# A change to a kernel

A Trainium2 kernel in raw Bass. Each change is traced through the code before it is run; then its result is given, and at the end why.

## The inputs

The reference program's inputs, by name, type and shape:

~~~text
L0_attn_x: float32 [4, 512, 128]
L0_attn_norm_w: float32 [128]
L0_attn_Wq: float32 [128, 128]
L0_attn_Wk: float32 [128, 128]
L0_attn_Wv: float32 [128, 128]
L0_attn_Wbeta: float32 [8, 128]
L0_attn_bbeta: float32 [8]
L0_attn_Wig: float32 [8, 128]
L0_attn_big: float32 [8]
L0_attn_Wog: float32 [8, 128]
L0_attn_bog: float32 [8]
L0_attn_Wout: float32 [128, 128]
L0_attn_bout: float32 [128]
L0_ffn_weight: float32 [128, 128]
L0_ffn_aux_weight1: float32 [128, 128]
L0_ffn_aux_weight2: float32 [128, 128]
L0_ffn_bias: float32 [128]
L1_attn_weight: float32 [2048, 128]
L1_ffn_router_w: float32 [128, 8]
L1_ffn_router_b: float32 [8]
L1_ffn_w1: float32 [8, 128, 512]
L1_ffn_b1: float32 [8, 512]
L1_ffn_w2: float32 [8, 512, 128]
L1_ffn_b2: float32 [8, 128]
L1_ffn_game_emb: float32 [8, 128]
L2_attn_w_qkv: float32 [128, 384]
L2_attn_wo: float32 [128, 128]
L2_attn_lambda_q1: float32 [8]
L2_attn_lambda_q2: float32 [8]
L2_attn_lambda_k1: float32 [8]
L2_attn_lambda_k2: float32 [8]
L2_attn_norm_w: float32 [16, 8]
L2_ffn_router_w: float32 [8, 128]
L2_ffn_w1: float32 [8, 128, 512]
L2_ffn_w2: float32 [8, 512, 128]
L3_attn_Wq: float32 [128, 128]
L3_attn_Wk: float32 [128, 128]
L3_attn_Wv: float32 [128, 128]
L3_attn_norm_w: float32 [8, 16]
L3_attn_Wo: float32 [128, 128]
L3_attn_bo: float32 [128]
L3_attn_diff_weight: float32 []
L3_ffn_gate_w: float32 [128, 8]
L3_ffn_w1: float32 [8, 128, 64]
L3_ffn_w2: float32 [8, 64, 128]
L3_ffn_w3: float32 [8, 128, 64]
~~~

## The kernel

This version passes the check below. Parts that the changes do not touch are left out, as marked.

~~~python
from contextlib import ExitStack
import numpy as np
import concourse.bass as bass
from concourse import mybir
F32 = mybir.dt.float32
I32 = mybir.dt.int32
U32 = mybir.dt.uint32
BF16 = mybir.dt.bfloat16
ALU = mybir.AluOpType
ACT = mybir.ActivationFunctionType
AX = mybir.AxisListType.X
P = 128
B, L, C = 4, 512, 128
NT = B * L // P
# ... lines 15 to 20 left out
NH0, DH0 = 8, 16
# ... lines 22 to 28 left out
        self.sem = ctx.enter_context(nc.semaphore(name))
# ... lines 30 to 37 left out
class Chain:
    def __init__(self, eng, signal, base=0):
        self.eng, self.counted, self.base, self.n = eng, signal, base, 0
    def link(self, ins):
        self.n += 1
        ins.then_inc(self.counted.sem, 1)
        self.eng.wait_ge(self.counted.sem, self.counted.at(self.base + self.n))
def constants():
    r = np.arange(P)
    c = {"ident": np.eye(P, dtype=np.float32)}
    c["upto"] = (r[:, None] <= r[None, :]).astype(np.float32)
    c["after"] = (r[:, None] > r[None, :]).astype(np.float32)
# ... lines 50 to 55 stand in the diff
    cos = np.tile(np.cos(ang), (1, 2 * 2 * NH0)).astype(np.float32)
    sin = np.tile(np.concatenate([-np.sin(ang), np.sin(ang)], axis=1), (1, 2 * NH0)).astype(np.float32)
    c["cos"] = cos.reshape(TB, P, 256).transpose(1, 0, 2).reshape(P, -1)
    c["sin"] = sin.reshape(TB, P, 256).transpose(1, 0, 2).reshape(P, -1)
    c["prefer"] = np.tile((E - np.arange(E)).astype(np.float32), (P, 1))
    for k, n in SLOT_TILES.items():
        m = k * NT
        cols = [128.0 * np.arange(16), (np.arange(E)[None, :] < np.arange(E)[:, None]).reshape(-1), np.arange(P),
                1.0 + np.arange(m)]
        per_row = [r[:, None], (m + 1 + np.arange(n))[None, :] * P + r[:, None]]
        c[f"fixed{k}"] = np.concatenate([everywhere(np.concatenate(cols))] + per_row + [everywhere(np.arange(n))],
                                        axis=1).astype(np.float32)
    for kind, dv, group in ((2, 8, 2), (3, 16, 1)):
        sel = np.zeros((P, group, 4, dv + 1), np.float32)
        for q in range(group):
            for j in range(4):
                at = 32 * j + 16 * q
                sel[at:at + dv + 1, q, j] = np.eye(dv + 1, dtype=np.float32)
        c[f"sel{kind}"] = sel.reshape(P, group * 4 * (dv + 1))
    return c
def build(nc, a, out, upto=12, start=0):
    with ExitStack() as ctx:
# ... lines 78 to 83 left out
        k.load()
# ... lines 85 to 88 left out
class Kernel:
    def __init__(self, nc, ctx, a, out):
# ... lines 91 to 94 left out
        sb = self.sb
# ... lines 96 to 99 left out
        self.identb = sb("identb", [P, P], BF16)
# ... lines 101 to 103 left out
        self.psum = ctx.enter_context(nc.psum_tensor("psum", [P, 8, 512], F32))
        self.banks = [self.psum[:, i, :] for i in range(8)]
# ... lines 106 to 109 left out
        names = "fresh stats moments variance root shift rows rows_act turned ready".split()
        self.norm = {n: self.semaphore_of(f"norm_{n}") for n in names}
    def sb(self, name, shape, dt=F32, ctx=None):
        return (ctx or self.ctx).enter_context(self.nc.sbuf_tensor(name, shape, dt))
# ... lines 114 to 116 left out
    def dram(self, name, shape):
        if name not in self.drams:
            self.drams[name] = self.nc.dram_tensor(name, shape, F32).ap()
        return self.drams[name]
    def semaphore_of(self, name):
        if name not in self.named:
            self.named[name] = Signal(self.nc, self.ctx, name)
        return self.named[name]
    def load(self):
        nc, a = self.nc, self.a
        loaded = [self.semaphore_of(f"loaded{b}") for b in range(B)]
        consts = self.semaphore_of("loaded_consts")
        with nc.Block() as block:
            @block.sync
            def _(sp):
                for b in range(B):
                    sp.dma_start(self.X[:, b * TB:(b + 1) * TB, :], a["x"][:, b * TB:(b + 1) * TB, :]
                                 ).then_inc(loaded[b].sem, 16)
                sp.dma_start(self.ident[:], a["ident"]).then_inc(consts.sem, 16)
                sp.dma_start(self.prefer[:], a["prefer"]).then_inc(consts.sem, 16)
            @block.scalar
            def _(act):
                act.preload_act_table(ACT.Sqrt)
            @block.vector
            def _(dve):
                for b in range(B):
                    dve.wait_ge(loaded[b].sem, 16)
                    self.moments(dve, b)
                dve.wait_ge(consts.sem, 32)
                dve.tensor_copy(self.identb[:], self.ident[:])
                self.spread_of(dve)
        self.moments_passed()
    def store(self):
        stored = self.semaphore_of("stored")
        with self.nc.Block() as block:
            @block.sync
            def _(sp):
                sp.dma_start(self.out, self.X[:]).then_inc(stored.sem, 16)
                sp.wait_ge(stored.sem, 16)
    def moments(self, dve, b):
        S = self.norm
# ... lines 158 to 163 left out
        S = self.norm
# ... lines 165 to 169 left out
        S = self.norm
# ... lines 171 to 179 left out
    def norm_rows(self, dve):
        S, rs = self.norm, self.rs
# ... lines 182 to 184 left out
        for b in range(B):
            for t in range(b * TB, (b + 1) * TB - (1 if b else 0)):
                ins = dve.tensor_scalar(self.N[:, t, :], self.X[:, t, :], self.mv[:, t, 0:1], rs[:, 2, t:t + 1],
                                        ALU.subtract, ALU.mult)
# ... lines 189 to 194 left out
    def norm_last_row(self, act, b):
        S, rs = self.norm, self.rs
        act.wait_ge(S["shift"].sem, S["shift"].at(1))
        t = (b + 1) * TB - 1
        act.activation(self.N[:, t, :], self.X[:, t, :], ACT.Identity, bias=rs[:, 3, t:t + 1], scale=rs[:, 2, t:t + 1]
                       ).then_inc(S["rows_act"].sem, 1)
    def norm_take(self, act, b):
        S = self.norm
# ... lines 203 to 211 left out
        S = self.norm
# ... lines 213 to 217 left out
        S = self.norm
# ... lines 219 to 224 left out
        S = self.norm
# ... lines 226 to 230 left out
    def ffn0(self):
        nc, a = self.nc, self.a
        wload = self.semaphore_of("ffn0_weights")
# ... lines 234 to 244 left out
        folded = self.semaphore_of("ffn0_folded")
        folds = self.semaphore_of("ffn0_folds")
        lin = self.semaphore_of("ffn0_linear")
        biased = self.semaphore_of("ffn0_biased")
        tanhed = self.semaphore_of("ffn0_tanh")
        w, banks, X = self.f0w, self.banks, self.X
        fresh = self.norm["fresh"]
        with nc.Block() as block:
# ... lines 253 to 255 left out
            def _(pe):
                def linear(b):
                    self.norm_ready(pe, b)
                    for j in range(TB):
                        t = b * TB + j
                        last = pe.matmul(banks[b][:, j * P:(j + 1) * P], self.nT[:, t * P:(t + 1) * P],
                                         self.f0wc[:], start=True, stop=True)
                    last.then_inc(lin.sem, 1)
                self.norm_turn(pe, 0)
                self.norm_turn(pe, 1)
                if first:
                    pe.wait_ge(wload.sem, 32)
                    pe.matmul(banks[4][:, 0:P], w[:, 1, :], w[:, 0, :], start=True, stop=True).then_inc(folded.sem, 1)
                    pe.wait_ge(folds.sem, 1)
                    pe.matmul(banks[5][:, 0:P], self.f0wt[:], w[:, 2, :], start=True, stop=True).then_inc(folded.sem, 1)
                    pe.wait_ge(folds.sem, 2)
                for b in range(B):
                    linear(b)
                    if b + 2 < B:
                        self.norm_turn(pe, b + 2)
            @block.vector
            def _(dve):
                self.norm_rows(dve)
                if first:
                    dve.wait_ge(folded.sem, 1)
                    dve.tensor_copy(self.f0wt[:], banks[4][:, 0:P]).then_inc(folds.sem, 1)
                    dve.wait_ge(folded.sem, 2)
                    dve.tensor_copy(self.f0wc[:], banks[5][:, 0:P]).then_inc(folds.sem, 1)
                for b in range(B):
                    dve.wait_ge(lin.sem, lin.at(b + 1))
                    dve.tensor_tensor(y[:, b * TB:(b + 1) * TB, :], banks[b][:].rearrange("p (t c) -> p t c", t=TB),
                                      self.f0bias[:].unsqueeze(1).broadcast_to([P, TB, P]),
                                      ALU.add).then_inc(biased.sem, 1)
                for b in range(B):
                    dve.wait_ge(tanhed.sem, tanhed.at(b + 1))
                    s = slice(b * TB, (b + 1) * TB)
                    dve.scalar_tensor_tensor(out=X[:, s, :], in0=y[:, s, :], scalar=0.5, in1=X[:, s, :],
                                             op0=ALU.mult, op1=ALU.add).then_inc(fresh.sem, 1)
                    if b:
                        dve.wait_ge(fresh.sem, fresh.at(b))
                        self.moments(dve, b - 1)
                dve.wait_ge(fresh.sem, fresh.at(B))
                self.moments(dve, B - 1)
                self.spread_of(dve)
            @block.scalar
            def _(act):
                self.norm_columns(act)
                act.preload_act_table(ACT.Tanh)
                for b in range(B):
                    act.wait_ge(biased.sem, biased.at(b + 1))
                    s = slice(b * TB, (b + 1) * TB)
                    act.activation(y[:, s, :], y[:, s, :], ACT.Tanh).then_inc(tanhed.sem, 1)
                act.preload_act_table(ACT.Sqrt)
# ... lines 309 to 316 left out
    def gla(self):
        nc, a, X, nT, banks, psum = self.nc, self.a, self.X, self.nT, self.banks, self.psum
        stage = ExitStack()
        def sb(name, shape, dt=F32):
            return self.sb(f"g_{name}", shape, dt, stage)
        W3 = 3 * C
        NG = 3 * NH0
        WA = sb("WA", [P, W3 + NG])
        NWC = sb("NWC", [P, 1])
        GB = sb("GB", [P, NG])
        WO = sb("WO", [P, C])
        BO = sb("BO", [P, C])
        COS = sb("COS", [P, TB * 2 * C])
        SIN = sb("SIN", [P, TB * 2 * C])
        UPTO = sb("UPTO", [P, P])
        AFTER = sb("AFTER", [P, P])
        FUT = sb("FUT", [P, L])
        FUTB = sb("FUTB", [P, L], BF16)
# ... lines 335 to 343 stand in the diff
        EM = sb("EM", [P, NT, NH0])
        GV = sb("GV", [P, NT, NH0])
# ... lines 346 to 357 stand in the diff
        A = sb("A", [P, 2, NH0 * P])
        Y1 = sb("Y1", [P, C])
        Y2 = sb("Y2", [P, C])
        YO = sb("YO", [P, 2, C])
        YT = sb("YT", [P, 2, C])
        UM = sb("UM", [P, C])
        M = sb("M", [P, B, C])
# ... lines 365 to 384 stand in the diff
                    self.norm_turn(pe, b)
                pe.wait_ge(S["weighted"].sem, 1)
                for t in range(NT):
                    self.norm_ready(pe, t // TB)
                    last = pe.matmul(banks[0][:, t * NG:(t + 1) * NG], nT[:, t * P:(t + 1) * P], WA[:, W3:W3 + NG],
                                     start=True, stop=True)
# ... lines 391 to 398 stand in the diff
                act.preload_act_table(ACT.Exp)
                act.wait_ge(S["logs"].sem, 1)
# ... lines 401 to 408 stand in the diff
                                          ACT.Exp)
                last.then_inc(S["sumexp"].sem, 1)
            @block.vector
            def _(dve):
# ... lines 413 to 419 stand in the diff
                dve.tensor_scalar(WA[:], WA[:], NWC[:, 0:1], None, ALU.mult).then_inc(S["weighted"].sem, 1)
                self.norm_rows_done(dve, B - 1)
                dve.tensor_tensor(X[:], X[:], BO[:].unsqueeze(1).broadcast_to([P, NT, C]), ALU.add)
                dve.wait_ge(S["gates"].sem, 1)
                z, az, neg = Z[:, 0], Z[:, 1], Z[:, 2]
                ch.link(dve.tensor_tensor(z, banks[0][:, 0:NT * NG].rearrange("p (t g) -> p t g", g=NG),
                                          GB[:].unsqueeze(1).broadcast_to([P, NT, NG]), ALU.add))
                ch.link(dve.tensor_scalar(neg, z, -1.0, None, ALU.mult))
# ... lines 428 to 436 stand in the diff
                                          ALU.mult))
                dve.tensor_reduce(MD[:], Z[:, 0, :, 0:NH0], AX, ALU.add)
        class Item:
            def __init__(self, c, b, off=0, first=False, last=False):
                k, self.b = (b + off) // B, (b + off) % B
                self.real = not (first and b + off < 0) and not (last and b + off >= B)
# ... lines 443 to 447 left out
        def need(eng, name, it, done):
            if not (isinstance(it.n, int) and it.n + done <= 0):
                eng.wait_ge(S[name].sem, it.n + S[name].at(done))
# ... lines 451 to 453 left out
            with eng.Fori(1, TB - 1) as c:
                for b in range(B):
                    step(c, b, False, False)
            for b in range(B):
                step(TB - 1, b, False, True)
        def per_head(ap, it, w):
# ... lines 460 to 477 stand in the diff
                    if new.real:
                        stage_tile(new)
                    if nxt.real:
                        spread(nxt)
                for b in range(3):
                    stage_tile(Item(0, b))
                spread(Item(0, 0))
                drive(pool, step)
            @block.tensor
            def _(pe):
                def early(it):
                    need(pe, "tile", it, 1)
# ... lines 490 to 504 stand in the diff
                    need(pe, "qkTc", it, 0)
                    for s in range(2):
                        last = pe.transpose(banks[3][:, s * P:(s + 1) * P], QK[:, it.b, s * P:(s + 1) * P], self.ident[:])
                    last.then_inc(S["qkT"].sem, 1)
                def sim(it):
# ... lines 510 to 518 stand in the diff
                    pe.matmul(banks[6][:, 2 * C:3 * C], QK[:, it.b, C:2 * C], VE[:, it.b, :], start=True, stop=True)
                    pe.matmul(banks[6][:, C:2 * C], QKT[:, it.p, 0:P], M[:, it.b, :], start=True, stop=True)
                    need(pe, "attn", it, 1)
                    for h in range(NH0):
                        s = slice(h * DH0, (h + 1) * DH0)
                        last = pe.matmul(banks[6][:, s], A[:, it.p, h * P:(h + 1) * P], VG[:, it.b, s],
                                         start=True, stop=True)
                    last.then_inc(S["mixed"].sem, 1)
                def turn_out(it):
                    need(pe, "yo", it, 1)
                    need(pe, "x", it, 0)
                    pe.transpose(banks[7][:, P:2 * P], YO[:, it.p, :], self.ident[:]).then_inc(S["yT"].sem, 1)
                def out(it):
                    need(pe, "yTc", it, 1)
                    pe.matmul(banks[7][:, 0:C], YT[:, it.p, :], WO[:], start=True, stop=True).then_inc(S["outp"].sem, 1)
                def step(c, b, first, last):
                    old, now, nxt, new = (Item(c, b, off, first, last) for off in (-1, 0, 1, 2))
                    sim(now)
                    if old.real:
                        turn_out(old)
                    if nxt.real:
                        turn(nxt)
                    if new.real:
                        early(new)
# ... lines 543 to 548 stand in the diff
                drive(pe, step)
                turn_out(end)
                out(end)
            @block.scalar
            def _(act):
                act.preload_act_table(ACT.Exp)
# ... lines 555 to 562 stand in the diff
                def take_y(it):
                    need(act, "yT", it, 1)
                    act.activation(YT[:, it.p, :], banks[7][:, P:2 * P], ACT.Copy).then_inc(S["yTc"].sem, 1)
                def step(c, b, first, last):
                    old, nxt, new = (Item(c, b, off, first, last) for off in (-1, 1, 2))
                    if old.real:
# ... lines 569 to 571 left out
                    if new.real:
                        decay(new)
                decay(Item(0, 0))
                decay(Item(0, 1))
# ... lines 576 to 580 left out
            def _(dve):
                def early(it):
                    need(dve, "proj", it, 1)
                    need(dve, "rot", it, 0)
                    qk = banks[0][:, 0:2 * C].rearrange("p (g i d) -> p g i d", i=2, d=DH0 // 2)
                    t2 = T2[:].rearrange("p (g i d) -> p g i d", i=2, d=DH0 // 2)
                    angles = bass.ds(it.angles, 2 * C)
                    sin = SIN[:, angles].rearrange("p (g i d) -> p g i d", i=2, d=DH0 // 2)
# ... lines 589 to 592 left out
                    v = banks[0][:, 2 * C:W3].rearrange("p (h d) -> p h d", h=NH0)
                    dve.tensor_tensor(VG[:, it.b].rearrange("p (h d) -> p h d", h=NH0), v, per_head(GV, it, DH0),
                                      ALU.mult)
                    dve.tensor_tensor(VE[:, it.b].rearrange("p (h d) -> p h d", h=NH0), v, per_head(GE, it, DH0),
                                      ALU.mult).then_inc(S["vv"].sem, 1)
                    need(dve, "rope", it, 1)
                    dve.tensor_tensor(QK[:, it.b, :], T1[:], T2[:], ALU.add).then_inc(S["rot"].sem, 1)
                def decayed(it):
                    need(dve, "sim", it, 1)
                    need(dve, "decay", it, 1)
                    dve.tensor_tensor(A[:, it.p, :], psum[:, 4:6, :].rearrange("p a n -> p (a n)"), D[:, it.b, :],
                                      ALU.mult).then_inc(S["attn"].sem, 1)
                def gated(it):
                    need(dve, "mixed", it, 1)
                    need(dve, "state", it, 0)
                    need(dve, "yo", it, 0)
                    ch = Chain(dve, S["ystep"], it.n * 2)
                    y1, y2 = Y1[:].rearrange("p (h d) -> p h d", h=NH0), Y2[:].rearrange("p (h d) -> p h d", h=NH0)
                    dve.tensor_tensor(UM[:], banks[6][:, 2 * C:3 * C], BM[:], ALU.mult)
                    ch.link(dve.tensor_tensor(y1, banks[6][:, C:2 * C].rearrange("p (h d) -> p h d", h=NH0),
                                              per_head(EF, it, DH0), ALU.mult))
                    ch.link(dve.tensor_tensor(Y2[:], banks[6][:, 0:C], Y1[:], ALU.add))
                    dve.tensor_tensor(YO[:, it.p].rearrange("p (h d) -> p h d", h=NH0), y2,
                                      per_head(SG[:, :, NH0:2 * NH0], it, DH0), ALU.mult).then_inc(S["yo"].sem, 1)
                    dve.scalar_tensor_tensor(out=M[:, it.b, :], in0=M[:, it.b, :], scalar=MD[:, bass.ds(it.tile, 1)],
                                             in1=UM[:], op0=ALU.mult, op1=ALU.add).then_inc(S["state"].sem, 1)
                def residual(it):
                    need(dve, "outp", it, 1)
                    xt = X[:, bass.ds(it.tile, 1)].rearrange("p o c -> p (o c)")
# ... lines 622 to 633 left out
                def summed(it):
                    need(dve, "x", it, 1)
# ... lines 636 to 646 left out
    def route(self, weights, counted, loaded, sync):
        nc, nT, rt, cw = self.nc, self.nT, self.rt, self.cw
        names = "scored step shifted powered".split()
        S = {n: self.semaphore_of(f"route_{n}") for n in names}
        steps_seen = []
        s3 = [P, NT, E]
        def over(col):
            return col.unsqueeze(2).broadcast_to(s3)
        with nc.Block() as block:
# ... lines 656 to 658 left out
            def _(pool):
                for s in counted:
                    if not s.start:
                        s.credit(pool)
            @block.tensor
            def _(pe):
                def scores(b):
                    self.norm_ready(pe, b)
                    for t in range(b * TB, (b + 1) * TB):
                        last = pe.matmul(self.banks[0][:, t * E:(t + 1) * E], nT[:, t * P:(t + 1) * P], weights,
                                         start=True, stop=True)
                    last.then_inc(S["scored"].sem, 1)
                self.norm_turn(pe, 0)
                self.norm_turn(pe, 1)
                pe.wait_ge(loaded.sem, 48)
                for b in range(B):
                    scores(b)
                    if b + 2 < B:
                        self.norm_turn(pe, b + 2)
            @block.scalar
            def _(act):
                self.norm_columns(act)
                act.preload_act_table(ACT.Exp)
                act.wait_ge(S["shifted"].sem, S["shifted"].at(1))
                act.activation(rt[:, 1], rt[:, 0], ACT.Exp).then_inc(S["powered"].sem, 1)
            @block.vector
            def _(dve):
                ch = Chain(dve, S["step"])
                logits = self.banks[0][:, 0:NT * E].rearrange("p (t e) -> p t e", e=E)
                v, e, best, tie, first = rt[:, 0], rt[:, 1], rt[:, 2], rt[:, 3], rt[:, 4]
                def best_of(values, into):
# ... lines 690 to 692 left out
                    ch.link(dve.tensor_tensor(tie, tie, self.prefer[:].unsqueeze(1).broadcast_to(s3), ALU.mult))
# ... lines 694 to 698 left out
                dve.tensor_tensor(v, logits, over(best[:, :, 1]), ALU.subtract).then_inc(S["shifted"].sem, 1)
# ... lines 700 to 714 left out
    def moe(self, kind):
        nc, a, X, N, nT, rt, banks = self.nc, self.a, self.X, self.N, self.nT, self.rt, self.banks
        one, K = kind == 1, kind
# ... lines 718 to 721 left out
        def sb(name, shape, dt=F32):
            return self.scratch(f"m_{name}", shape, dt, stage)
        router = sb("router", [P, E])
        fixed = sb("fixed", [P, FIXED[kind]])
        UPTO = sb("UPTO", [P, P])
# ... lines 727 to 741 left out
        PSUM = sb("PSUM", [P, M])
# ... lines 743 to 760 left out
        aux = [(router[:], f"router{kind}"), (fixed[:], f"fixed{kind}"), (UPTO[:], "upto")]
# ... lines 762 to 772 left out
        small = self.semaphore_of("moe_small")
        rows_dram = self.dram("rows", ((1 + NT) * P, C))
        y_dram = self.dram(f"y{kind}", ((1 + M + R) * P, C))
        def load(sp):
            for dst, name in aux:
                sp.dma_start(dst, a[name]).then_inc(small.sem, 16)
        fresh = self.norm["fresh"]
        names = ("chosen ranked placed spread inverted indexed experts tabled turned xt up gelu "
                 "down y chosen_t bias bias_t added mixed weighed").split()
        S = {n: self.semaphore_of(f"moe_{n}") for n in names}
        S |= {n: self.semaphore_of(f"route_{n}") for n in ("scored", "step", "shifted", "powered")}
        stored = self.semaphore_of("moe_stored")
        resident = self.semaphore_of("moe_resident")
        gathered = [self.semaphore_of(f"moe_gathered{i}") for i in range(AHEAD)]
        scattered = [self.semaphore_of(f"moe_scattered{i}") for i in range(3)]
        weights = [self.semaphore_of(f"moe_weights{i}") for i in range(DEEP)]
        back = [self.semaphore_of(f"moe_back{b}") for b in range(B)]
        w = a[f"w_{kind}"]
        at = 0
# ... lines 792 to 797 left out
        with nc.Block() as block:
            @block.sync
            def _(sp):
                load(sp)
# ... lines 802 to 810 left out
                for r in range(R):
# ... lines 812 to 814 left out
                    sp.dma_start(W[:, r % DEEP, :], w[bass.ds(e, 1), :, 0:HI].rearrange("e p n -> p (e n)")
# ... lines 816 to 825 left out
            def _(pool):
                def gather(r):
                    if r >= AHEAD:
                        pool.wait_ge(S["turned"].sem, S["turned"].at(r - AHEAD + 1))
                    pool.indirect_dma_start(XG[:, r % AHEAD, :], None, rows_dram,
                                            bass.IndirectOffsetOnAxis(ap=ROWS[:, 0, r:r + 1].bitcast(U32), axis=0)
                                            ).then_inc(gathered[r % AHEAD].sem, 16)
                def scatter(r):
                    pool.wait_ge(S["y"].sem, S["y"].at(r + 1))
                    pool.indirect_dma_start(y_dram, bass.IndirectOffsetOnAxis(ap=ROWS[:, 1, r:r + 1].bitcast(U32), axis=0),
                                            Y[:, r % 3, :], None).then_inc(scattered[r % 3].sem, 16)
                pool.wait_ge(stored.sem, stored.at(16 * (B + 1)))
                pool.wait_ge(S["indexed"].sem, S["indexed"].at(1))
                for r in range(AHEAD):
                    gather(r)
                for r in range(R):
                    scatter(r)
                    if r + AHEAD < R:
                        gather(r + AHEAD)
            @block.tensor
            def _(pe):
# ... lines 847 to 860 left out
                def down(r):
# ... lines 862 to 868 left out
                    for it in range(IT):
                        last = pe.matmul(banks[4 + r % 2][:, 0:P], H[:, r % 2, it * P:(it + 1) * P], DOWN[:, bass.ds(e, 1), it * P:(it + 1) * P].rearrange("p e n -> p (e n)"),
                                         start=(it == 0), stop=(it == IT - 1))
                    last.then_inc(S["down"].sem, 1)
                def bias(b):
# ... lines 874 to 877 left out
                    pe.matmul(banks[6 + b % 2], OHT[:], b2[:, b * L:(b + 1) * L], start=True, stop=True
                              ).then_inc(S["bias"].sem, 1)
# ... lines 880 to 897 left out
                if one:
                    pe.matmul(banks[7][:, 0:P], OH[:].rearrange("p e m -> p (e m)"), self.identb[:],
# ... lines 900 to 909 left out
                for r in range(R):
# ... lines 911 to 915 left out
                    if one and r in (2, 3, 6, 7):
                        bias((2, 3, 6, 7).index(r))
            @block.scalar
            def _(act):
                best = rt[:, 2]
                self.norm_columns(act)
                if not one:
                    act.preload_act_table(ACT.Exp)
                    act.wait_ge(S["shifted"].sem, S["shifted"].at(1))
                    act.activation(rt[:, 1], rt[:, 0], ACT.Exp)
                    act.activation(best[:, :, 1], best[:, :, 0], ACT.Exp).then_inc(S["powered"].sem, 1)
# ... lines 927 to 953 left out
            def _(dve):
# ... lines 955 to 985 left out
                if not one:
                    dve.tensor_tensor(best[:, :, 0], CS[:, 1], CS[:, 0], ALU.subtract)
                    dve.tensor_tensor(v, logits, over(CS[:, 0]), ALU.subtract).then_inc(S["shifted"].sem, 1)
# ... lines 989 to 1016 left out
                dve.tensor_scalar(RHS[:, :, 1, :], EQ[:], const["row"], None, ALU.mult).then_inc(S["placed"].sem, 1)
# ... lines 1018 to 1066 left out
                def add_bias(b):
                    t = slice(b * TB, (b + 1) * TB)
                    dve.wait_ge(S["bias"].sem, S["bias"].at(b + 1))
# ... lines 1070 to 1133 left out
    def ffn3(self):
        nc, a, X, nT, cw, banks = self.nc, self.a, self.X, self.nT, self.cw, self.banks
        rload = self.semaphore_of("f3_weights")
# ... lines 1137 to 1152 left out
        S = {n: self.semaphore_of(f"f3_{n}") for n in names}
# ... lines 1154 to 1169 left out
        with nc.Block() as block:
            @block.gpsimd
            def _(pool):
                def stage_tile(t, p, first):
                    if not first:
                        pool.wait_ge(S["proj"].sem, t + S["proj"].at(-1))
                    pool.tensor_copy(n_[:, p, :], nT[:, bass.ds(t * P, P)]).then_inc(S["tile"].sem, 1)
                for t in range(2):
                    stage_tile(t, t, True)
                with pool.Fori(1, M) as i:
                    for p in range(2):
                        stage_tile(i * 2 + p, p, False)
            @block.tensor
            def _(pe):
                def project(t, p, first=False):
# ... lines 1185 to 1189 left out
                    last.then_inc(S["proj"].sem, 1)
# ... lines 1191 to 1213 left out
            def _(act):
                act.preload_act_table(ACT.Tanh)
                def tanh(t, p):
                    act.wait_ge(S["z"].sem, t + S["z"].at(1))
                    act.activation(th[:, p, :], z[:, p, 0, :], ACT.Tanh, scale=0.5).then_inc(S["tanh"].sem, 1)
                def step(t, p, last=0):
                    if last < 2:
                        tanh(t + 1, 1 - p)
                    act.wait_ge(S["turned"].sem, t + S["turned"].at(1))
                    act.activation(hT[:, p, :], banks[4 + p], ACT.Copy).then_inc(S["hT"].sem, 1)
                tanh(0, 0)
                drive(act, step)
                act.preload_act_table(ACT.Sqrt)
            @block.vector
            def _(dve):
                def hidden(t, p, first=False):
                    dve.wait_ge(S["proj"].sem, t + S["proj"].at(1))
# ... lines 1231 to 1266 left out
    def diff_attention(self, kind):
        nc, a, X, N, nT, psum, banks = self.nc, self.a, self.X, self.N, self.nT, self.psum, self.banks
# ... lines 1269 to 1283 left out
        def sb(name, shape, dt=F32):
            return self.sb(f"{name}_{kind}", shape, dt, stage)
# ... lines 1286 to 1323 left out
        S = {n: self.semaphore_of(f"at_{n}") for n in names}
        aload = self.semaphore_of("at_load")
        written = [self.semaphore_of(f"da_written{s}") for s in range(2)]
        stacked = [self.semaphore_of(f"da_stacked{h}") for h in range(4)]
        filled = self.semaphore_of("da_filled")
        zeroed = self.semaphore_of("da_zeroed")
        fixed = self.semaphore_of("da_fixed")
        def load(sp):
            for dst, name in aux:
                sp.dma_start(dst, a[name]).then_inc(aload.sem, 16)
            sp.wait_ge(filled.sem, filled.at(1))
            for b in range(B):
                for s in range(2):
                    sp.dma_start(scratch[s, b, FIRST:].rearrange("c p t -> p c t"),
                                 FIX[:, s].unsqueeze(1).broadcast_to([P, 8 - FIRST, L])).then_inc(fixed.sem, 16)
# ... lines 1339 to 1386 left out
        with nc.Block() as block:
            @block.sync
            def _(sp):
                done = ("qk_high", "qk_mid", "qk_low")
                load(sp)
                for b in range(B):
                    for s in range(2):
                        for part, at in copies[s]:
                            sp.wait_ge(S[done[part]].sem, S[done[part]].at(2 * b + s + 1))
                            step = at[1] - at[0] if len(at) > 1 else 1
                            sp.dma_start(scratch[s, b, at[0]:at[-1] + 1:step].rearrange("c p t -> p c t"),
                                         PART[:, s, part].unsqueeze(1).broadcast_to([P, len(at), L])
                                         ).then_inc(written[s].sem, 16)
                    if b == 0:
                        sp.wait_ge(fixed.sem, fixed.at(32 * B))
                    for s in range(2):
                        sp.wait_ge(written[s].sem, written[s].at(16 * len(copies[s]) * (b + 1)))
                    for h in range(2):
# ... lines 1405 to 1409 left out
                        half = slice(4 * h, 4 * h + 4)
# ... lines 1411 to 1417 left out
            def _(pe):
# ... lines 1419 to 1434 left out
                def peak(n, i):
                    qt, jp = divmod(i, 2)
                    if n % (per_b // 2) == 0 and i == 0:
                        b, h = divmod(2 * n // per_b, 2)
                        half = stacked[b % 2 * 2 + h]
                        pe.wait_ge(half.sem, half.at(16 * 2 * slots * (b // 2 + 1)))
# ... lines 1441 to 1534 left out
            def _(act):
                def high(b, s, src):
                    act.wait_ge(S["qk_proj"].sem, S["qk_proj"].at(2 * b + s + 1))
                    if b:
                        act.wait_ge(written[s].sem, written[s].at(16 * len(copies[s]) * b))
# ... lines 1540 to 1577 left out
                if kind == 2:
                    act.wait_ge(S["lam_dot"].sem, S["lam_dot"].at(1))
                    act.activation(LD[:], LD[:], ACT.Exp).then_inc(S["lam_dot"].sem, 1)
                for s in range(2):
                    act.wait_ge(written[s].sem, written[s].at(16 * len(copies[s])))
                act.wait_ge(fixed.sem, fixed.at(32 * B))
                for h in range(2):
                    if h == 1:
                        act.wait_ge(stacked[0].sem, stacked[0].at(16 * 2 * slots))
                    for j in range(slots):
                        to, half = slice(j * width, (j + 1) * width), slice(4 * h, 4 * h + 4)
                        src = scratch[1, 0].rearrange("c (d k g) t -> k (c d) g t", k=slots, g=8)[j, :, half, :]
                        act.dma_start(KM[to, 0, half, j % half_slots, :], src).then_inc(stacked[h].sem, 16)
# ... lines 1591 to 1752 left out
        for half in stacked:
# ... lines 1754 to 1763 left out
    def attention1(self):
        nc, a, X, N, nT, psum, banks = self.nc, self.a, self.X, self.N, self.nT, self.psum, self.banks
# ... lines 1766 to 1770 left out
        def sb(name, shape, dt=F32):
            return self.sb(f"{name}_1", shape, dt, stage)
# ... lines 1773 to 1784 left out
        S = {n: self.semaphore_of(f"at_{n}") for n in names}
        aload = self.semaphore_of("at_load")
        written = [self.semaphore_of(f"da_written{s}") for s in range(2)]
        stacked = [self.semaphore_of(f"da_stacked{h}") for h in range(4)]
        def load(sp):
            sp.dma_start(ORDER[:], a["order1"]).then_inc(aload.sem, 16)
            sp.dma_start(WL[:].rearrange("p h c -> p (h c)"), a["wl1"]).then_inc(aload.sem, 16)
# ... lines 1792 to 1809 left out
        with nc.Block() as block:
            @block.sync
            def _(sp):
                done = ("qk_high", "qk_mid", "qk_low")
                load(sp)
                for b in range(B):
                    for part in range(3):
                        sp.wait_ge(S[done[part]].sem, S[done[part]].at(b + 1))
                        for s in range(2):
                            for which, at in copies[s]:
                                if which == part:
                                    step = at[1] - at[0] if len(at) > 1 else 1
                                    sp.dma_start(scratch[s, b, at[0]:at[-1] + 1:step].rearrange("c p t -> p c t"),
                                                 PART[:, part].unsqueeze(1).broadcast_to([P, len(at), L])
                                                 ).then_inc(written[s].sem, 16)
                    for s in range(2):
                        sp.wait_ge(written[s].sem, written[s].at(16 * len(copies[s]) * (b + 1)))
# ... lines 1827 to 1836 left out
            def _(pe):
# ... lines 1838 to 1849 left out
                def score(n, i):
                    kt, j = divmod(i, slots)
                    b, g = divmod(n, per_b)
                    if i == 0 and g % 4 == 0:
                        half = stacked[b % 2 * 2 + g // 4]
                        pe.wait_ge(half.sem, half.at(16 * 2 * slots * (b // 2 + 1)))
# ... lines 1856 to 1901 left out
            def _(act):
                def high(b, src):
                    act.wait_ge(S["qk_proj"].sem, S["qk_proj"].at(b + 1))
                    if b:
                        for s in range(2):
                            act.wait_ge(written[s].sem, written[s].at(16 * len(copies[s]) * b))
# ... lines 1908 to 1929 left out
                for s in range(2):
                    act.wait_ge(written[s].sem, written[s].at(16 * len(copies[s])))
# ... lines 1932 to 1945 left out
            def _(dve):
                def rest(b, src):
# ... lines 1948 to 1950 left out
                    dve.tensor_tensor(REST[:], src, PART[:, 0, :], ALU.subtract).then_inc(S["qk_rest"].sem, 1)
# ... lines 1952 to 1995 left out
            def _(pool):
                for b in range(B):
                    pool.wait_ge(S["qk_mid"].sem, S["qk_mid"].at(b + 1))
                    if b:
                        for s in range(2):
                            pool.wait_ge(written[s].sem, written[s].at(16 * len(copies[s]) * b))
                    pool.tensor_tensor(PART[:, 2, :], REST[:], PART[:, 1, :], ALU.subtract
                                       ).then_inc(S["qk_low"].sem, 1)
# ... lines 2004 to 2015 left out
        for half in stacked:
            half.passed(16 * 2 * slots * B // 2)
        stage.close()
    def attention_out(self, kind, ON, NW, WO, MIX, BO, EX):
        nc, X, banks = self.nc, self.X, self.banks
        fresh = self.norm["fresh"]
        step, sqrt_in, sqrt_out, ready, proj, turned, taken = (
            self.semaphore_of(f"out_{n}") for n in "step sqrt_in sqrt_out ready proj turned taken".split())
# ... lines 2024 to 2030 left out
        with nc.Block() as block:
            @block.vector
            def _(dve):
# ... lines 2034 to 2056 left out
                for b in range(B):
                    dve.wait_ge(proj.sem, proj.at(b + 1))
# ... lines 2059 to 2074 left out
            def _(act):
                act.wait_ge(sqrt_in.sem, sqrt_in.at(1))
                act.activation(RM[:, 2, :], RM[:, 1, :], ACT.Sqrt).then_inc(sqrt_out.sem, 1)
                if kind == 3:
                    for b in range(B):
                        act.wait_ge(turned.sem, turned.at(b + 1))
                        act.activation(ONT[:, b * L:(b + 1) * L], banks[b], ACT.Copy).then_inc(taken.sem, 1)
            @block.tensor
            def _(pe):
                if kind == 3:
                    for b in range(B):
                        pe.wait_ge(ready.sem, ready.at(b + 1))
                        for j in range(TB):
                            last = pe.transpose(banks[b][:, j * P:(j + 1) * P], ON[:, b * TB + j, :], self.ident[:])
                        last.then_inc(turned.sem, 1)
                for b in range(B):
                    src = taken if kind == 3 else ready
                    pe.wait_ge(src.sem, src.at(b + 1))
                    for j in range(TB):
                        last = pe.matmul(banks[4 + b][:, j * P:(j + 1) * P], ONT[:, b * L + j * P:b * L + (j + 1) * P],
                                         WO[:], start=True, stop=True)
                    last.then_inc(proj.sem, 1)
# ... lines 2097 to 2151 left out
def kernel(**inputs):
# ... lines 2153 to 2155 left out
    arrays = {f"in_{name}_dram": x for name, x in layout(inputs).items()}
# ... lines 2157 to 2162 left out
~~~

## The check

Each version is built for the chip and then run in the instruction-level simulator with its race detector on. The run must end, and the outputs must be finite and agree with the reference within bounds. A version can fail by a data race, a semaphore race, a deadlock, NaN or inf, wrong values, a read of memory that it has not written, or a refusal by the build. The simulator fills memory that was never written with NaN and refuses most reads of bytes that still belong to an earlier tile.

## Change 1, to the kernel above

~~~diff
--- before.py
+++ after.py
@@ -50,6 +50,9 @@
     c["future"] = np.tile(np.where(r[:, None] > r[None, :], np.float32(NEG), np.float32(0)), (1, 4))
     c["headmask"] = (r[:, None] // DH0 == np.arange(NH0)[None, :]).astype(np.float32)
     c["blockmask"] = (r[:, None] // DH0 == r[None, :] // DH0).astype(np.float32)
+    c["quarter"] = (r[:, None] // DH0 % 4 == np.arange(4)[None, :]).astype(np.float32)
+    of_head = (np.arange(3 * NH0)[:, None] % NH0 == np.arange(NH0)[None, :]).astype(np.float32)
+    c["headrows"] = np.repeat(of_head, P, axis=1)
     half = DH0 // 2
     inv = (1.0 / 10000.0 ** (np.arange(half, dtype=np.float32) / half)).astype(np.float32)
     ang = np.arange(L, dtype=np.float32)[:, None] * inv[None, :]
@@ -335,9 +338,16 @@
         HM = sb("HM", [P, NH0])
         BM = sb("BM", [P, P])
         ONES = sb("ONES", [P, P])
-        MINUS = sb("MINUS", [P, P])
+        QUART = sb("QUART", [P, 4])
+        HR = sb("HR", [3 * NH0, NH0 * P])
+        HRB = sb("HRB", [3 * NH0, NH0, P], BF16)
+        NCUM = sb("NCUM", [P, NT, NH0])
+        CR = sb("CR", [P, 2, P])
+        CP = sb("CP", [P, 3, P], BF16)
+        CT = sb("CT", [3 * NH0, NT, P], BF16)
         Z = sb("Z", [P, 4, NT, NG])
-        LS = sb("LS", [P, NT, NG])
+        LS = sb("LS", [P, NT, 2 * NH0])
+        LF = sb("LF", [P, NT * NH0])
         SG = sb("SG", [P, NT, 2 * NH0])
         EF = sb("EF", [P, NT, NH0])
         EE = sb("EE", [P, NT, NH0])
@@ -346,12 +356,11 @@
         GE = sb("GE", [P, NT, NH0])
         MD = sb("MD", [P, NT])
         HS = sb("HS", [P, 2, P])
-        CU = sb("CU", [P, 2, NH0, P])
         T1 = sb("T1", [P, 2 * C])
         T2 = sb("T2", [P, 2 * C])
         QK = sb("QK", [P, B, 2 * C])
         QKT = sb("QKT", [P, 2, 2 * C])
-        QX = sb("QX", [P, 2, NH0, P])
+        QX = sb("QX", [P, 2, 4, P])
         VG = sb("VG", [P, B, C])
         VE = sb("VE", [P, B, C])
         D = sb("D", [P, B, NH0 * P])
@@ -365,20 +374,29 @@
         loaded = self.semaphore_of("gla_load")
         arrays = [(WA, "gla_w"), (NWC, "gla_nw"), (GB, "gla_gb"), (WO, "gla_wo"), (BO, "gla_bo"), (COS, "cos"),
                   (SIN, "sin"), (UPTO, "upto"), (AFTER, "after"), (FUT, "future"), (HM, "headmask"),
-                  (BM, "blockmask")]
+                  (BM, "blockmask"), (QUART, "quarter"), (HR, "headrows")]
+        cum_dram = nc.dram_tensor("cum_parts", (NT * NH0, 3, P), BF16).ap()
+        written = self.semaphore_of("gla_cum_written")
+        landed = self.semaphore_of("gla_cum_landed")
         def load(sp):
             for dst, name in arrays:
                 sp.dma_start(dst[:], a[name]).then_inc(loaded.sem, 16)
-        names = "weighted gates logs exps sums sumexp step".split()
-        loop_names = ("tile cumul expand proj expo decay rot vv qkT qkTc "
+        names = "weighted gates logs exps sums sumexp step cumstep split headrows".split()
+        loop_names = ("tile expand proj expo decay rot vv qkT qkTc "
                  "sim attn mixed yo state yT yTc outp x rope ystep").split()
         S = {n: self.semaphore_of(f"gla_{n}") for n in names + loop_names}
         with nc.Block() as block:
-            block.sync(load)
+            @block.sync
+            def _(sp):
+                load(sp)
+                sp.wait_ge(S["split"].sem, 1)
+                sp.dma_start(cum_dram, CP[:]).then_inc(written.sem, 16)
             @block.gpsimd
             def _(pool):
                 for n in loop_names:
                     S[n].credit(pool)
+                pool.wait_ge(loaded.sem, 16 * len(arrays))
+                pool.tensor_copy(HRB[:].rearrange("r h t -> r (h t)"), HR[:]).then_inc(S["headrows"].sem, 1)
             @block.tensor
             def _(pe):
                 for b in range(B):
@@ -391,8 +409,8 @@
                 last.then_inc(S["gates"].sem, 1)
                 pe.wait_ge(S["logs"].sem, 2)
                 for n, m in enumerate((UPTO, AFTER, ONES)):
-                    last = pe.matmul(banks[1 + n][:, 0:NT * NH0], m[:], LS[:, :, 0:NH0], start=True, stop=True)
-                last.then_inc(S["sums"].sem, 1)
+                    last = pe.matmul(banks[1 + n][:, 0:NT * NH0], m[:], LF[:], start=True, stop=True)
+                pe.matmul(banks[4][:, 0:P], LF[:], UPTO[:], start=True, stop=True).then_inc(S["sums"].sem, 1)
             @block.scalar
             def _(act):
                 self.norm_columns(act)
@@ -401,8 +419,8 @@
                 act.activation(Z[:, 3], Z[:, 1], ACT.Exp, scale=-1.0).then_inc(S["exps"].sem, 1)
                 act.wait_ge(S["exps"].sem, 1)
                 act.activation(Z[:, 3], Z[:, 3], ACT.Ln, bias=1.0).then_inc(S["exps"].sem, 1)
-                act.wait_ge(S["logs"].sem, 2)
-                act.activation(SG[:], LS[:, :, NH0:NG], ACT.Exp)
+                act.wait_ge(S["logs"].sem, 3)
+                act.activation(SG[:], LS[:], ACT.Exp)
                 act.wait_ge(S["sums"].sem, 1)
                 for n, e in enumerate((EF, EE, EM)):
                     last = act.activation(e[:], banks[1 + n][:, 0:NT * NH0].rearrange("p (t h) -> p t h", h=NH0),
@@ -413,7 +431,6 @@
                 ch = Chain(dve, S["step"])
                 self.norm_rows(dve)
                 dve.memset(ONES[:], 1.0)
-                dve.memset(MINUS[:], -1.0)
                 dve.memset(M[:], 0.0)
                 dve.wait_ge(loaded.sem, 16 * len(arrays))
                 dve.tensor_copy(FUTB[:], FUT[:])
@@ -428,9 +445,18 @@
                 dve.tensor_tensor(az, z, neg, ALU.max).then_inc(S["logs"].sem, 1)
                 ch.link(dve.tensor_scalar(neg, neg, 0.0, None, ALU.max))
                 dve.wait_ge(S["exps"].sem, 2)
-                dve.scalar_tensor_tensor(out=LS[:], in0=neg, scalar=-1.0, in1=Z[:, 3], op0=ALU.mult,
+                dve.scalar_tensor_tensor(out=LF[:].rearrange("p (t h) -> p t h", h=NH0), in0=neg[:, :, 0:NH0], scalar=-1.0,
+                                         in1=Z[:, 3, :, 0:NH0], op0=ALU.mult, op1=ALU.subtract).then_inc(S["logs"].sem, 1)
+                dve.scalar_tensor_tensor(out=LS[:], in0=neg[:, :, NH0:NG], scalar=-1.0, in1=Z[:, 3, :, NH0:NG], op0=ALU.mult,
                                          op1=ALU.subtract).then_inc(S["logs"].sem, 1)
+                dve.wait_ge(S["sums"].sem, 1)
+                parts = Chain(dve, S["cumstep"])
+                parts.link(dve.tensor_copy(CP[:, 0], banks[4][:, 0:P]))
+                parts.link(dve.tensor_tensor(CR[:, 0], banks[4][:, 0:P], CP[:, 0], ALU.subtract))
+                parts.link(dve.tensor_copy(CP[:, 1], CR[:, 0]))
+                dve.tensor_tensor(CP[:, 2], CR[:, 0], CP[:, 1], ALU.subtract).then_inc(S["split"].sem, 1)
                 dve.wait_ge(S["sumexp"].sem, 1)
+                dve.tensor_scalar(NCUM[:].rearrange("p t h -> p (t h)"), banks[1][:, 0:NT * NH0], -1.0, None, ALU.mult)
                 ch.link(dve.tensor_scalar(GV[:], SG[:, :, 0:NH0], DH0 ** -0.5, None, ALU.mult))
                 dve.tensor_tensor(GE[:], GV[:], EE[:], ALU.mult)
                 ch.link(dve.tensor_tensor(Z[:, 0, :, 0:NH0], EM[:], HM[:].unsqueeze(1).broadcast_to([P, NT, NH0]),
@@ -460,18 +486,21 @@
             return ap[:, bass.ds(it.tile, 1)].rearrange("p o h -> p (o h)").unsqueeze(2).broadcast_to([P, NH0, w])
         end = Item(TB - 1, B - 1)
         with nc.Block() as block:
+            @block.sync
+            def _(sp):
+                sp.wait_ge(written.sem, 16)
+                for part in range(3):
+                    sp.dma_start(CT[part * NH0:(part + 1) * NH0],
+                                 cum_dram.rearrange("(n h) k t -> k h n t", h=NH0)[part]).then_inc(landed.sem, 16)
             @block.gpsimd
             def _(pool):
                 def stage_tile(it):
                     need(pool, "proj", it, -1)
                     pool.tensor_copy(HS[:, it.p, :], nT[:, bass.ds(it.column, P)]).then_inc(S["tile"].sem, 1)
-                    need(pool, "expo", it, -1)
-                    pool.tensor_tensor(CU[:, it.p], UPTO[:].unsqueeze(1).broadcast_to([P, NH0, P]),
-                                       per_head(LS[:, :, 0:NH0], it, P), ALU.mult).then_inc(S["cumul"].sem, 1)
                 def spread(it):
                     need(pool, "qkTc", it, 1)
-                    pool.tensor_tensor(QX[:, it.p], QKT[:, it.p, 0:P].unsqueeze(1).broadcast_to([P, NH0, P]),
-                                       HM[:].unsqueeze(2).broadcast_to([P, NH0, P]), ALU.mult
+                    pool.tensor_tensor(QX[:, it.p], QKT[:, it.p, 0:P].unsqueeze(1).broadcast_to([P, 4, P]),
+                                       QUART[:].unsqueeze(2).broadcast_to([P, 4, P]), ALU.mult
                                        ).then_inc(S["expand"].sem, 1)
                 def step(c, b, first, last):
                     nxt, new = (Item(c, b, off, first, last) for off in (1, 3))
@@ -490,15 +519,13 @@
                     need(pe, "vv", it, 0)
                     pe.matmul(banks[0][:, 0:W3], HS[:, it.p, :], WA[:, 0:W3], start=True, stop=True
                               ).then_inc(S["proj"].sem, 1)
-                    need(pe, "cumul", it, 1)
                     need(pe, "decay", it, 0)
                     for s in range(2):
-                        h4 = CU[:, it.p, 4 * s:4 * s + 4, :].rearrange("p h t -> p (h t)")
-                        pe.matmul(banks[1 + s], ONES[:], h4, start=True, stop=False)
+                        pe.matmul(banks[1 + s], self.identb[:], FUTB[:], start=True, stop=False)
                         for h in range(4):
-                            pe.matmul(banks[1 + s][:, h * P:(h + 1) * P], CU[:, it.p, 4 * s + h, :], MINUS[:],
-                                      start=False, stop=False)
-                        last = pe.matmul(banks[1 + s], self.identb[:], FUTB[:], start=False, stop=True)
+                            last = pe.matmul(banks[1 + s][:, h * P:(h + 1) * P], HRB[:, 4 * s + h, :],
+                                             CT[:, bass.ds(it.tile, 1), :].rearrange("r o t -> r (o t)"),
+                                             start=False, stop=h == 3)
                     last.then_inc(S["expo"].sem, 1)
                 def turn(it):
                     need(pe, "rot", it, 1)
@@ -510,9 +537,9 @@
                     need(pe, "expand", it, 1)
                     need(pe, "attn", it, 0)
                     for s in range(2):
-                        last = pe.matmul(banks[4 + s], QKT[:, it.p, P:2 * P],
-                                         QX[:, it.p, 4 * s:4 * s + 4, :].rearrange("p h t -> p (h t)"),
-                                         start=True, stop=True)
+                        half = slice(64 * s, 64 * s + 64)
+                        last = pe.matmul(banks[4 + s], QKT[half, it.p, P:2 * P],
+                                         QX[half, it.p].rearrange("p h t -> p (h t)"), start=True, stop=True)
                     last.then_inc(S["sim"].sem, 1)
                 def mixed(it):
                     need(pe, "state", it, 0)
@@ -543,6 +570,7 @@
                     if old.real:
                         out(old)
                     mixed(now)
+                pe.wait_ge(landed.sem, 48)
                 early(Item(0, 0))
                 early(Item(0, 1))
                 turn(Item(0, 0))
@@ -555,8 +583,10 @@
                 def decay(it):
                     need(act, "expo", it, 1)
                     need(act, "attn", it, -3)
-                    act.activation(D[:, it.b, :], psum[:, 1:3, :].rearrange("p a n -> p (a n)"), ACT.Exp
-                                   ).then_inc(S["decay"].sem, 1)
+                    for h in range(NH0):
+                        last = act.activation(D[:, it.b, h * P:(h + 1) * P], banks[1 + h // 4][:, h % 4 * P:(h % 4 + 1) * P],
+                                              ACT.Exp, bias=NCUM[:, bass.ds(it.tile, 1), h].rearrange("p o -> p o"))
+                    last.then_inc(S["decay"].sem, 1)
                 def take_qk(it):
                     need(act, "qkT", it, 1)
                     act.activation(QKT[:, it.p, :], banks[3][:, 0:2 * P], ACT.Copy).then_inc(S["qkTc"].sem, 1)
~~~

### Trace

1. Hunks in order.
- Constants: `quarter` [128,4] and `headrows` [24,1024] are added.
- Buffers: MINUS and CU go. QUART, HR, HRB (bf16), NCUM, CR, CP (bf16), CT (bf16 [24,16,128]) and LF come. LS shrinks to 16 columns, QX to 4 groups.
- Loads: two more arrays; DRAM `cum_dram`; semaphores `written`, `landed`, `cumstep`, `split`, `headrows`; `cumul` goes.
- Block 1, SP: stores CP after `split`. Pool: HR to HRB, increments `headrows`.
- Block 1, PE: sums read LF; a new matmul into bank 4 carries `sums`.
- Block 1, ACT: SG waits for `logs` 3.
- Block 1, DVE: LF and LS written separately; bank 4 split into CP; NCUM from bank 1.
- Block 2, SP: three loads into CT. Pool: CU product removed, QX from QUART.
- Block 2, PE: exponent from identb·FUTB and HRB·CT; `sim` on 64-partition halves; wait `landed` 48.
- Block 2, ACT: eight activations with NCUM bias.

2. Count of `logs`. `az` gives 1, LF gives 2, LS gives 3, all on DVE in order. PE waits for 2 and reads LF only. ACT waits for 3 and reads LS. Each value has one meaning.

3. Bank 4 in block 1. `pe.matmul(banks[4][:, 0:P], LF[:], UPTO[:])`: LF is [128,128] since NT·NH0 = 16·8. The output row (t h), column j, is the cumulative sum up to j. `sums` moves to this matmul. The Trainium skill, "PSUM — Partial Sum Buffer", states that matmuls complete in program order, so `sums` covers banks 1 to 3 as well. DVE waits for `sums` 1 before reading bank 4, while ACT reads banks 1 to 3: different banks. Which banks `norm_turn` uses is left out; the `gates` matmuls follow `norm_ready` for every b.

4. Split chain. CP[:,0] is linked, CR[:,0] is linked, CP[:,1] is linked, and CP[:,2] reads CR[:,0] and CP[:,1] after both links. The subtract takes one PSUM input (bank 4) and one SBUF input, which is legal. CP[:,2] is a bf16 SBUF output. `split` fires on the last write, and the two earlier parts were waited for by DVE itself, so SP's `wait_ge(S["split"].sem, 1)` covers all of CP. Three bf16 parts carry about 24 bits, enough for the exponent.

5. NCUM. Does DVE's read of bank 1 collide with ACT's read? The line stands after `dve.wait_ge(S["sumexp"].sem, 1)`, and `sumexp` fires on ACT's last activation, on bank 3, behind its read of bank 1. Closed. NCUM carries no increment; its reader is ACT in block 2, and bank 1 is overwritten by PE in block 2. Both orders depend on the block end, see step 7.

6. DRAM round trip. `cum_dram` is (128,3,128) bf16 and CP is [128,3,128] bf16: no cast, so SP may issue it. SP waits for `written` 16 before reading. `(n h) k t -> k h n t` at `[part]` gives [8,16,128], matching `CT[part*8:(part+1)*8]`, which starts at partitions 0, 8, 16 as a DMA destination. The last dimension is 256 contiguous bytes. Three DMAs share `landed`, and PE waits for the full 48, which only all three can reach. All 24 rows and 16 tiles of CT are written.

7. HRB. Pool waits for `loaded` at 16·14 = 224, the full count, then copies and increments `headrows`. No printed line waits for `headrows`. Is PE's read of HRB in block 2 ordered? The same question holds for NCUM. The printed code shows data carried over this boundary: DVE writes `GE` and `MD` with no `then_inc` of their own; `BM`, `COS` and `HM` are loaded under `loaded`, and the old pool code of block 2 first reads `UPTO` and `LS` with no wait before it. `identb` is written in `load` without increment and read by PE in `gla`. For those first pool reads of `UPTO` and `LS` the check passes only if the block end orders engines' completed instructions. The pool copy is an engine instruction inside block 1, so it falls under the same order. The Trainium skill does not say what a block end does. The DMA into `cum_dram` does not rely on it: `written` is waited for explicitly. With no waiter, the `headrows` increment cannot race with a wait.

8. Exponent group, s = 0 and s = 1. identb·FUTB writes all 512 columns of bank 1+s with `start=True`, setting the written bits. Then h = 0..3 add into columns h·128..(h+1)·128. lhsT is `HRB[:, 4s+h, :]` [24,128], rhs is `CT[:, tile, :]` [24,128], both bf16 from partition 0. HRB row r is 1 where r % 8 equals the head, so the product is the sum of the three parts, cum[t], on every partition p. The old group gave cum[t] − cum[p] + future. The new one gives cum[t] + future, and ACT adds bias NCUM[p, tile, h] = −cum[p], from bank 1 = UPTOᵀ·LF. The values agree. `stop=h == 3` marks one closing matmul on the last quarter; the old code closed with a whole-bank matmul, but the closing flag has no effect on the data. The register offset `bass.ds(it.tile, 1)` is on the moving operand, not on the weights; `moe` uses the same form with `DOWN`. Tile 15 reads CT columns 1920..2047, in bounds.

9. Removed waits. `need(pe, "cumul")` and `need(pool, "expo", -1)` guarded CU only. HS keeps `need(pool, "proj", it, -1)`. Banks 1 and 2 keep `need(pe, "decay", it, 0)`, with `decay` now on the eighth activation, behind the other seven on ACT's queue. D keeps `need(act, "attn", it, -3)`.

10. `decay`. h = 0 reads bank 1 columns 0..127, h = 5 bank 2 columns 128..255, h = 7 bank 2 columns 384..511, written to D at h·128. The bias is a [128,1] fp32 operand at a register offset, element tile·8 + h, at most 127. The DVE code uses such a pointer scalar in `MD[:, bass.ds(it.tile, 1)]`; acceptance on ACT is not shown by the printed lines.

11. QX. `QUART[p, j]` is 1 where p//16 % 4 = j. For half s, partitions 64s..64s+63 hold heads 4s..4s+3, and group j keeps head 4s+j. Contraction over that half gives the score of head 4s+j in bank 4+s, columns j·128 onward: the same layout as before. Who protects QX[:, p] from overwriting? `spread(n)` waits for `qkTc` n+1, which follows `turn(n)` on PE, issued after `sim(n−1)` and `sim(n−2)`; slot p was last read by `sim(n−2)`. This chain is unchanged.

12. Row tiles. The two `sim` matmuls now run on row tiles 0 and 64. The Trainium skill, "PSUM — Partial Sum Buffer", warns that different row tiles must not write one bank at once. They write bank 4 and bank 5. The next write to bank 5 is again tile 64, after `attn`. The neighbours on PE write other banks: `mixed` bank 6 before, `turn_out` bank 7 after. In banks 1 and 2 a 128-row matmul is followed by 24-row matmuls that all start at row 0, sharing that row group, so no two disjoint row tiles meet there. Both operands of each half start at the same partition, 0 or 64.

13. Space. Freed per partition: CU 8 KiB, QX 4 KiB, MINUS and LS 1 KiB. Added: HR 4, HRB 2, CT 4, NCUM 0.5, CR 1, CP 0.75, LF 0.5 KiB. The net is about zero. Semaphores grow by four.

14. Weighing. No certain fault was found. Counts, shapes and values agree. The riskiest new accesses are PE's read of HRB and ACT's read of NCUM in block 2, closed by the block end that the passing cross-engine reads already need, and the read of CT, closed by `pe.wait_ge(landed.sem, 48)`. Remaining risks are a build refusal of the register-offset bias, a refusal of the closing flag, and a race report on HRB. The forecast is a pass.

Verdict before the run: it passes the check (chance of passing: 66 in 100).

### Result

The version passed the check. It also gave the right result on a Trainium2 chip.

## Why change 1 passed

A near version failed with a data race:

~~~text
PsumBankConflict: PSUM bank conflict (core 0): PE WRITE(psum) and the earlier PE WRITE(psum) both use PSUM bank 4, partitions 0-31, and nothing orders them: the earlier instruction is PE instruction #95 and engine PE is only synchronized with PE instructions through #94. PSUM collision: two Tensor Engine matmuls from different row tiles (stationary operands at SBUF partitions 0 and 32, tiling mode 32x128) write the same PSUM bank quadrant (partitions 0-127 and 0-127) without ordering. The PE array runs different row tiles of one tiling mode concurrently; on trn2 this is NRT error 1004 (PSUM_COLLISION) at 4 or more fp32 columns per matmul and silently wrong sums at 1-2 columns.
[cut]
~~~

From that version to this one (the hunks that bear on the fault; 5 others are left out):

~~~diff
--- before.py
+++ after.py
@@ -537,8 +537,8 @@
                     need(pe, "expand", it, 1)
                     need(pe, "attn", it, 0)
-                    for h in (0, 4, 2, 6, 1, 5, 3, 7):
-                        two = slice(32 * (h // 2), 32 * (h // 2) + 32)
-                        last = pe.matmul(banks[4 + h // 4][:, h % 4 * P:(h % 4 + 1) * P], QKT[two, it.p, P:2 * P],
-                                         QX[two, it.p, h % 2, :], start=True, stop=True)
+                    for s in range(2):
+                        half = slice(64 * s, 64 * s + 64)
+                        last = pe.matmul(banks[4 + s], QKT[half, it.p, P:2 * P],
+                                         QX[half, it.p].rearrange("p h t -> p (h t)"), start=True, stop=True)
                     last.then_inc(S["sim"].sem, 1)
                 def mixed(it):
~~~

The new `sim` matmuls contract over part of the partitions, so they run as PE row tiles. The message gives the rule that step 12 cited: different row tiles of one tiling mode run concurrently and must not write one bank quadrant without ordering; program order on PE is not enough. The passing version holds through `half = slice(64 * s, 64 * s + 64)` with output `banks[4 + s]`: the tile at partition 0 writes only bank 4, the tile at 64 only bank 5.

The near version looped `for h in (0, 4, 2, 6, 1, 5, 3, 7)` with `two = slice(32 * (h // 2), 32 * (h // 2) + 32)` and output bank `4 + h // 4`. Head 0 uses rows from 0 into bank 4, head 4 rows from 64 into bank 5, head 2 rows from 32 into bank 4. No wait stands between them. This matches "stationary operands at SBUF partitions 0 and 32" and bank 4, so the pair is likely heads 0 and 2. Disjoint columns and one matmul in between did not protect it. At 128 columns per matmul, the message gives error 1004 on a chip (not run). The kernel before the change used full 128-row matmuls there.

The trace in hindsight. The forecast was right. Step 12 decided it: each 64-row tile has its own bank. Step 14 named HRB, NCUM and CT as the riskiest accesses and left the row tiles out, although the near version broke exactly there. Step 13 holds: freed is 8 + 4 + 0.5 + 0.5 = 13 KiB, and added is 12.75 KiB plus 16 bytes for QUART. Step 7 inferred the block-end order, and step 3 rested on left-out `norm_turn` lines. The pass and chip run settle the register-offset ACT bias, `stop=h == 3`, and the HRB and NCUM reads.

To carry over. When a matmul is cut into partition slices of its stationary operand, list the start partition and output bank of each piece: pieces of one tiling mode with different start partitions must not write the same bank quadrant without a wait or an explicit drain between them, even with disjoint columns.
